# A change to a kernel

A Trainium2 kernel in raw Bass. Each change is traced through the code before it is run; then its result is given, and at the end why.

## The inputs

From the reference program:

~~~python
kernel_name = 'mk_conv_attn_hybrid_d4_conv_nchw128_r4_6cc230'
~~~

The reference program's inputs, by name, type and shape:

~~~text
x: float32 [32, 32, 16, 16]
L0_conv_g: float32 [32]
L0_conv_w_qkv: float32 [384, 32]
L0_conv_mem_kv: float32 [2, 4, 32, 4]
L0_conv_w_out: float32 [32, 128]
L0_conv_b_out: float32 [32]
L1_conv_weight_comp: float32 [32, 169]
L1_conv_kpe: float32 [1, 1, 51, 51]
L2_attn_v_matrix: float32 [4, 8, 1, 32, 32]
L2_attn_q_matrix: float32 [4, 8, 1, 32, 32]
L2_ffn_router_w: float32 [32, 8]
L2_ffn_router_b: float32 [8]
L2_ffn_expert_w: float32 [8, 32, 32]
L2_ffn_expert_b: float32 [8, 32]
L3_attn_Wq: float32 [32, 32]
L3_attn_bq: float32 [32]
L3_attn_Wk: float32 [32, 32]
L3_attn_bk: float32 [32]
L3_attn_Wv: float32 [32, 32]
L3_attn_bv: float32 [32]
L3_attn_Wu: float32 [32, 64]
L3_attn_bu: float32 [64]
L3_attn_pos_w: float32 [1023]
L3_attn_ln_gamma: float32 [64]
L3_attn_ln_beta: float32 [64]
L3_attn_Wf: float32 [64, 32]
L3_attn_bf: float32 [32]
L3_ffn_ffn_w1: float32 [33, 19, 32, 128]
L3_ffn_ffn_b1: float32 [33, 19, 128]
L3_ffn_ffn_w2: float32 [33, 19, 128, 32]
L3_ffn_ffn_b2: float32 [33, 19, 32]
L3_ffn_wq: float32 [33, 19, 32, 32]
L3_ffn_wk: float32 [33, 19, 32, 32]
L3_ffn_wv: float32 [33, 19, 32, 32]
L3_ffn_wo: float32 [33, 19, 32, 32]
L3_ffn_attn_mask: bool [33, 19]
L3_ffn_ffn_mask: bool [33, 19]
~~~

## The kernel

This version passes the check below. Parts that the changes do not touch are left out, as marked.

~~~python
import concourse.bass as bass
import numpy as np
from concourse import mybir
from contextlib import ExitStack
F32 = mybir.dt.float32
BF16 = mybir.dt.bfloat16
I32 = mybir.dt.int32
ALU = mybir.AluOpType
ACT = mybir.ActivationFunctionType
AXX = mybir.AxisListType.X
B, C, H, W = 32, 32, 16, 16
N = H * W
J, G = 4, 8
S = N // 128
COLS = G * N
CH = 512
NCH = COLS // CH
# ... lines 18 to 27 left out
E = 8
AH, AHD = 4, 8
NB, NOPS, HID = 33, 19, 128
# ... lines 31 to 33 left out
EPS_GN, EPS_T, EPS_A = 1e-5, 1e-5, 1e-3
# ... lines 35 to 38 left out
        mm = pe.matmul(m.ps[32 * q:32 * q + 32, bank, 0:NQ], m.gather[:, g, :],
                       sq[:, g * N + q * NQ:g * N + (q + 1) * NQ], start=first, stop=final)
    return mm
SPREAD_SETS = ((0, 0, G // 2), (4, G // 2, G))
BANKS_FREE = NCH // 2
# ... lines 44 to 47 left out
    for bank, g0, g1 in SPREAD_SETS:
# ... lines 49 to 54 left out
def spread_chunk(m, k):
    bank, g0, g1 = SPREAD_SETS[k // BANKS_FREE]
# ... lines 57 to 60 left out
def keep_busy(pe, m, bank, n, what=None):
    t = m.lasting if what is None else what
    for _ in range(n):
        pe.matmul(m.ps[:, bank, :], t[:, 0:128], t[:, 0:CH], start=True, stop=True)
def token_norm(m, sem, name, parts, outs, eps, mean_w, gamma=None, ready=None):
# ... lines 66 to 75 left out
    ps = m.ps
# ... lines 77 to 86 left out
        for half in range(2):
# ... lines 88 to 94 left out
        for half in range(2):
# ... lines 96 to 108 left out
        for half in range(2):
# ... lines 110 to 140 left out
    norm = Mem()
    norm.pe, norm.dve, norm.act, norm.done = run_pe, run_dve, run_act, scaled
    norm.shifted = shifted
    return norm
def linear_attention(nc, m, sem, d):
    ps = m.ps
# ... lines 147 to 196 left out
    added = sem("la_added")
# ... lines 198 to 211 left out
    with nc.Block() as block:
        @block.tensor
        def _(pe):
# ... lines 215 to 302 left out
            pe.transpose(ps[:, 4, 0:64].bitcast(BF16), m.kparts[:, :, :].rearrange("p j r -> p (j r)"),
                         m.identb[:, :]).then_inc(turned, 1)
            pe.wait_ge(memexp_done, 1)
            pe.transpose(ps[0:MEM, 5, 0:128], m.kem[:, :], m.ident[:, :]).then_inc(mem_ready, 1)
# ... lines 307 to 343 left out
        def _(dve):
            own = sem("la_dve")
            for g in range(G):
                c = slice(g * N, (g + 1) * N)
                dve.tensor_scalar(m.z[:, c], m.x[:, c], m.bag[:, 2 * g:2 * g + 1], m.inv8[:, g:g + 1],
                                  ALU.subtract, ALU.mult).then_inc(z_made, 1)
            dve.wait_ge(z_made, G)
            for g in range(BY_ACT, G):
                c = slice(g * N, (g + 1) * N)
                dve.tensor_tensor(m.tmpB[:, c], m.z[:, c], m.z[:, c], ALU.mult).then_inc(squared_v, 1)
            dve.wait_ge(m.early_loaded, 16)
            dve.tensor_reduce(m.small[:, 0:1], m.memk[:, :], AXX, ALU.max).then_inc(own, 1)
# ... lines 356 to 362 left out
            dve.reciprocal(m.rstd[:, 0:NQ], m.rstd[:, NQ:2 * NQ]).then_inc(inv_ready, 1)
# ... lines 364 to 369 left out
            for k in range(NCH):
                c = slice(k * CH, (k + 1) * CH)
                dve.wait_ge(spread, k // BANKS_FREE + 1)
                dve.tensor_tensor(by_quarter(xn[:, c]), by_quarter(m.z[:, c]), spread_chunk(m, k),
                                  ALU.mult).then_inc(xn_ready, 1)
            for w in range(UN):
# ... lines 376 to 378 left out
                dve.tensor_reduce(m.kmax[:, b:b + 2], ps[:, j, :].rearrange("p (a n) -> p a n", a=2),
                                  AXX, ALU.max).then_inc(kmax_ready, 1)
# ... lines 381 to 387 left out
            def subtract_maxima(u):
                dve.tensor_reduce(by_head(q_stat(m.qmax, u)), q_bank(u), AXX, ALU.max).then_inc(qmax_ready, 1)
                dve.wait_ge(qmax_ready, u + 1)
                dve.tensor_tensor(q_unit(u), q_bank(u),
                                  by_head(q_stat(m.qmax, u)).unsqueeze(3).broadcast_to([128, J, HEADS, DH]),
                                  ALU.subtract).then_inc(qsub_done, 1)
            def invert_sums(u):
                dve.wait_ge(qexp_done, u + 1)
                dve.tensor_reduce(by_head(q_stat(m.qsum, u)), q_unit(u), AXX, ALU.add).then_inc(qsum_ready, 1)
                dve.wait_ge(qsum_ready, u + 1)
                dve.reciprocal(q_stat(m.qinv, u), q_stat(m.qsum, u)).then_inc(qinv_ready, 1)
            def sum_context(n):
                bank, b0, b1 = W2_BANKS[n]
                dve.wait_ge(w2_ready, n + 1)
                dve.tensor_tensor(m.w2sum[:, b0:b1, :], ps[:, bank, 0:(b1 - b0) * 33].rearrange("p (b c) -> p b c", c=33),
                                  m.kmem[:, b0:b1, :], ALU.add).then_inc(w2_summed, 1)
# ... lines 404 to 425 left out
            dve.reciprocal(m.ksum[:, :].unsqueeze(2), m.w2sum[:, :, C:C + 1]).then_inc(kinv_ready, 1)
# ... lines 427 to 429 left out
            dve.tensor_tensor(m.w2[:, :, :], m.w2sum[:, :, 0:C],
                              m.ksum[:, :, None].broadcast_to([128, B, C]), ALU.mult).then_inc(w2_scaled, 1)
            for k in range(NCH):
                c = slice(k * CH, (k + 1) * CH)
                dve.wait_ge(out_ready, k + 1)
                dve.scalar_tensor_tensor(m.x[:, c], ps[:, k, :], m.bout[:, 0:1], m.x[:, c],
                                         ALU.add, ALU.add).then_inc(added, 1)
        @block.scalar
        def _(act):
# ... lines 439 to 445 left out
            act.activation(m.kem[:, :], m.memk[:, :], ACT.Exp, bias=m.small[:, 1:2]).then_inc(memexp_done, 1)
            def copy_values(u):
                i = u % RND
                act.activation(m.vtok1[u][:, :, :, 0:C],
                               ps[:, 4:8, i * 128:(i + 1) * 128].rearrange("p j (h c) -> p j h c", h=HEADS),
                               ACT.Copy).then_inc(v_copied, 1)
            def key_exponentials(r, a):
                act.activation(ek[:, RND * r:RND * (r + 1), 2 * a:2 * a + 2, :].rearrange("p u j d -> p j u d"),
                               ps[:, 4 + 2 * a:6 + 2 * a, :].rearrange("p j (u d) -> p j u d", u=RND),
                               ACT.Exp).then_inc(kexp_done, 1)
            def query_exponentials(u):
                act.wait_ge(qsub_done, u + 1)
                act.activation(qt[:, u, :, :], qt[:, u, :, :], ACT.Exp).then_inc(qexp_done, 1)
            def copy_queries(u):
                g, s = divmod(u, S)
                act.wait_ge(qt_ready, u + 1)
                act.activation(qf[:, :, :].rearrange("p (j g) n -> p j g n", j=J)[:, :, g, s * 128:(s + 1) * 128],
                               ps[:, 7 - u % 2, :].rearrange("p (j n) -> p j n", j=J), ACT.Copy).then_inc(qt_copied, 1)
# ... lines 464 to 468 left out
            act.activation(m.kfac[:, :], m.kmax[:, :], ACT.Exp, bias=m.small[:, 0:1], scale=-1.0).then_inc(f_done, 1)
# ... lines 470 to 495 left out
        def _(sp):
# ... lines 497 to 506 left out
            for half, dst in enumerate((m.bl, m.br)):
                for q in range(8):
                    src = bass.AP(tensor=m.scratch_w.tensor, offset=m.scratch_w.offset + (q + half) * (2 * R + 1),
                                  ap=[[1, W], [CLASSES * (2 * R + 1), C], [1, W]])
                    sp.dma_start(dst[16 * q:16 * q + 16, :, :], src).then_inc(m.loaded_classes, 16)
        @block.gpsimd
        def _(pool):
            built = sem("la_pool")
            pool.wait_ge(m.lasting_loaded, 16 * 2)
            pool.tensor_copy(m.identb[:, :], m.ident[:, :]).then_inc(built, 1)
# ... lines 517 to 523 left out
            for q, (lo, hi) in enumerate(CLASS_SPANS):
                n = hi - lo + 1
                pool.tensor_copy(m.wclass[:, :, R - hi:R - lo + 1],
                                 wc[:, CLASS0:CLASS0 + CLASSES, CLASS0 + q:CLASS0 + q + 1]
                                 .broadcast_to([C, CLASSES, n])).then_inc(classes, 1)
# ... lines 529 to 535 left out
            pool.tensor_tensor(left, km, part[0], ALU.subtract).then_inc(parts, 1)
# ... lines 537 to 539 left out
            pool.tensor_tensor(part[2], left, part[1], ALU.subtract).then_inc(parts, 1)
            pool.wait_ge(f_done, 1)
            pool.wait_ge(w2mem_copied, 1)
            for half in range(2):
                g = slice(half * G // 2, (half + 1) * G // 2)
                pool.tensor_tensor(m.kmem[:, half * B // 2:(half + 1) * B // 2, :].rearrange("p (g j) c -> p g j c", j=J),
                                   m.kfac[:, :].rearrange("p (j g) -> p g j", j=J)[:, g, :].unsqueeze(3)
                                   .broadcast_to([128, G // 2, J, 33]),
                                   m.w2mem[:, None, None, :].broadcast_to([128, G // 2, J, 33]),
                                   ALU.mult).then_inc(memterm, 1)
            for u in range(UN):
                pool.wait_ge(qinv_ready, u + 1)
                pool.tensor_tensor(q_unit(u), q_unit(u), by_head(q_stat(m.qinv, u)).unsqueeze(3)
                                   .broadcast_to([128, J, HEADS, DH]), ALU.mult).then_inc(qnorm_done, 1)
def peripheral_convolution(nc, m, sem, d):
    ps = m.ps
    zt = m.tmpA
# ... lines 557 to 562 left out
    turned = sem("cv_turned")
    turned_copied = sem("cv_turned_copied")
    made = sem("cv_made")
# ... lines 566 to 573 stand in the diff
    norm = second_norm(m, sem, d)
    order = [(t, by_act) for i in range(HR) for t, by_act in ((i, False), (HR + i, True), (H + i, False))]
    made_by = [[n for n, (_, by_act) in enumerate(order) if by_act == who] for who in (True, False)]
    def source(t):
        return (1, t) if t < HR else (0, t - HR)
# ... lines 579 to 592 stand in the diff
            norm.sp(sp)
            sp.wait_ge(turned_copied, 1)
            last = d.pos_w.shape[0] - 1
# ... lines 596 to 613 stand in the diff
            pe.matmul(ps[:, 4, :], m.exchange[:, :], m.kmat_rev[:, :, :].rearrange("p s n -> p (s n)"),
                      start=True, stop=True).then_inc(turned, 1)
            keep_busy(pe, m, 7, 5)
            for q in range(NCH):
                pe.wait_ge(norm.done, 2 * (q + 1))
                for i in range(4):
                    t = 4 * q + i
                    mm = pe.transpose(ps[:, q, i * 128:(i + 1) * 128], m.z[:, t * 128:(t + 1) * 128], m.ident[:, :])
                mm.then_inc(yt_ready, 1)
            pe.wait_ge(norm.cast, 6)
            pe.wait_ge(norm.left, 4)
# ... lines 625 to 633 left out
                mm.then_inc(t_ready, 1)
            for n in range(NT - 4, NT):
                wait_tile(pe, n)
# ... lines 637 to 642 stand in the diff
                for step, half in (("own", 0), ("shared", 0), ("shared", 1), ("own", 1)):
                    for cc in range(4):
                        c = 4 * ci + cc
                        o = ps[32 * cc:32 * cc + 32, (4 + ci) % 8, 0:N]
# ... lines 647 to 649 left out
                            rhs = T[:, first:first + H, :].rearrange("p y (c x) -> p y c x", c=C)[:, :, c, :]
                            mm = pe.matmul(o, lhsT, rhs, start=(half == 0), stop=(half == 1))
                        else:
# ... lines 653 to 660 stand in the diff
            for q in range(NCH):
                act.wait_ge(yt_ready, q + 1)
                act.activation(zt[:, :].rearrange("p (s g x) -> p g s x", s=S, g=G)[:, 2 * q:2 * q + 2],
                               ps[:, q, :].rearrange("p (g s x) -> p g s x", g=2, s=S),
                               ACT.Copy).then_inc(yt_copied, 1)
# ... lines 666 to 681 stand in the diff
            for spent in m.spent[0]:
                pool.sem_clear(spent)
        @block.vector
        def _(dve):
            norm.dve(dve)
# ... lines 687 to 689 left out
            for w in made_by[1]:
# ... lines 691 to 693 left out
                dve.tensor_tensor(T[:, t, :].rearrange("p (c x) -> p c x", c=C),
                                  ps[:, w % 4, :].rearrange("p (c x) -> p c x", c=C),
                                  m.kmat[:, half, None, y * W:(y + 1) * W].broadcast_to([128, C, W]),
                                  ALU.add).then_inc(t_copied_v, 1)
# ... lines 698 to 707 stand in the diff
    HALVES = range(2)
    def pair(name):
        return [sem(f"lt_{name}_{hf}") for hf in HALVES]
# ... lines 711 to 727 left out
    added = sem("lt_added")
# ... lines 729 to 737 left out
    def spread(dve, dst, src):
        return dve.tensor_tensor(dst.rearrange("p g (j c) -> p g j c", j=J),
                                 src.unsqueeze(2).broadcast_to([128, GH, J, 32]),
                                 m.blkone[:, :].rearrange("p (j c) -> p j c", j=J).unsqueeze(1)
                                 .broadcast_to([128, GH, J, 32]), ALU.mult)
    norm = token_norm(m, sem, "ln1", [m.x], [m.z], EPS_T, m.blkmean)
    with nc.Block() as block:
        @block.tensor
        def _(pe):
            norm.pe(pe)
            for q in range(NCH):
                pe.wait_ge(norm.done, max(q + 1, BANKS_FREE))
                for i in range(4):
                    t = 4 * q + i
                    mm = pe.transpose(ps[:, q, i * 128:(i + 1) * 128], m.z[:, t * 128:(t + 1) * 128], m.ident[:, :])
# ... lines 753 to 828 left out
        def _(dve):
            norm.dve(dve)
            for hf in HALVES:
                dve.wait_ge(g_ready[hf], 1)
                dve.tensor_tensor(half(gbd, hf), by_batch(ps[:, 5 + 2 * hf, :]),
                                  m.blkone[:, None, :].broadcast_to([128, GH, 128]), ALU.mult).then_inc(g_masked[hf], 1)
            def mixed(L, hf):
# ... lines 836 to 838 left out
                dve.scalar_tensor_tensor(half(m.amat, hf), by_batch(bank_mw(hf)), 1.0 / (N * ZHEADS),
                                         m.ident32[:, None, :].broadcast_to([128, GH, 32]),
                                         ALU.mult, ALU.add).then_inc(a_made[hf], 1)
# ... lines 842 to 859 left out
            for k in range(NCH):
                c = slice(k * CH, (k + 1) * CH)
                dve.wait_ge(out_ready, k + 1)
                dve.tensor_tensor(m.x[:, c], m.x[:, c], ps[:, (2, 3, 4, 6)[k], :], ALU.add).then_inc(added, 1)
        @block.scalar
        def _(act):
            norm.act(act)
            for q in range(NCH):
                act.wait_ge(zt_ready, q + 1)
                act.activation(zt[:, q * CH:(q + 1) * CH], ps[:, q, :], ACT.Copy).then_inc(zt_copied, 1)
            def copy_projected(L, hf):
                for q in range(NCH // 2 * hf, NCH // 2 * hf + NCH // 2):
                    act.wait_ge(p_ready[hf], NCH // 2 * L + q % (NCH // 2) + 1)
                    act.activation(m.pmat[:, 2 * q:2 * q + 2, :].rearrange("p g d -> p (g d)"), ps[:, q, :],
                                   ACT.Copy).then_inc(p_copied[hf], 1)
            def copy_right(L, hf):
                if L < LAYERS - 1:
                    act.wait_ge(r_ready[hf], L + 1)
                    act.activation(half(m.rmat, hf), by_batch(bank_rg(hf)), ACT.Copy).then_inc(r_copied[hf], 1)
                act.wait_ge(wt_ready[hf], L + 1)
                act.activation(half(m.wt, hf), by_batch(bank_mw(hf)), ACT.Copy).then_inc(wt_copied[hf], 1)
# ... lines 881 to 888 left out
def mixture_of_experts(nc, m, sem):
    ps = m.ps
    z = m.z
# ... lines 892 to 897 stand in the diff
    gt_ready = sem("me_gt_ready")
    gt_copied = sem("me_gt_copied")
    gate_ready = sem("me_gate_ready")
    gated = sem("me_gated")
    out_ready = sem("me_out_ready")
    added = sem("me_added")
# ... lines 904 to 911 stand in the diff
        def _(pe):
# ... lines 913 to 939 stand in the diff
                k, grp, _ = steps_of[J * q]
                if grp == 0:
                    if k >= 2:
                        pe.wait_ge(added, k - 1)
                    for i in range(3):
                        pe.matmul(ps[:, 6 + k % 2, :], m.ebbd[:, i, :], m.gt[:, k * CH:(k + 1) * CH],
                                  start=(i == 0), stop=False)
                pe.wait_ge(gated, J * (q + 1))
                for j in range(J):
                    mm = pe.matmul(ps[32 * j:32 * j + 32, 6 + k % 2, :], m.ew4[:, grp, :], m.gz[:, (J * q + j) % GZ, :],
                                   start=False, stop=(grp == 1))
                mm.then_inc(out_ready, 1)
        @block.sync
        def _(sp):
            sp.wait_ge(norm.done, NCH)
# ... lines 955 to 957 left out
        def add(dve, k):
            c = slice(k * CH, (k + 1) * CH)
            dve.wait_ge(out_ready, 2 * (k + 1))
            dve.tensor_tensor(m.x[:, c], m.x[:, c], ps[:, 6 + k % 2, :], ALU.add).then_inc(added, 1)
        @block.vector
        def _(dve):
            norm.dve(dve)
            n = 0
            def step(ins):
                nonlocal n
# ... lines 968 to 1005 stand in the diff
                dve.wait_ge(gate_ready, w + 1)
                if w >= GZ and w % J == 0:
                    dve.wait_ge(out_ready, (w - GZ) // J + 1)
                dve.tensor_tensor(m.gz[:, w % GZ, :], m.zrep[:, j, k * CH:(k + 1) * CH], ps[:, w % GATE_BANKS, :],
                                  ALU.mult).then_inc(gated, 1)
                if w % E == E - 1 and k >= 1:
                    add(dve, k - 1)
            add(dve, NCH - 1)
# ... lines 1014 to 1025 stand in the diff
            pool.memset(m.gparts[:, :, 3, :], 0.0).then_inc(parts_made, 1)
            for spent in m.spent[2]:
                pool.sem_clear(spent)
def squared_attention(nc, m, sem):
    ps = m.ps
    z = m.z
    vm = m.vm
    vtok = m.tmpA
    exact = [m.tmpB, m.rstd]
# ... lines 1035 to 1055 left out
    def rows_of(j):
        return slice(32 * j, 32 * j + 32)
    def diagonal(u):
        return m.att[:, u % SLOTS, :, :].rearrange("p k (d n) -> p k d n", n=128)[:, :, 0::2, :]
    norm = token_norm(m, sem, "ln3", [m.x], [m.z], EPS_T, m.blkmean)
    with nc.Block() as block:
        @block.tensor
        def _(pe):
            norm.pe(pe)
            for x in range(2):
                for k in range(NCH):
                    if x == 0:
                        pe.wait_ge(norm.done, max(k + 1, BANKS_FREE))
# ... lines 1069 to 1077 left out
            def scores(u0):
# ... lines 1079 to 1086 left out
                for s in range(S):
                    at = g * N + s * 128
                    for u in (u0, u0 + 1):
                        for k in range(2):
                            rows = rows_of(2 * order[u][2] + k)
# ... lines 1092 to 1126 left out
        def _(dve):
# ... lines 1128 to 1133 left out
            def copy_out(g):
                dve.wait_ge(pv_ready, UG * (g + 1))
                dve.tensor_copy(m.sapa[:, :, g * N:(g + 1) * N],
                                ps[:, 6 + g % 2, :].rearrange("p (i n) -> p i n", i=2)).then_inc(pv_copied, 1)
# ... lines 1138 to 1140 left out
            for k in range(NCH):
                dve.wait_ge(v_ready, k + 1)
                dve.tensor_tensor(vtok[:, k * CH:(k + 1) * CH].rearrange("p (a d) -> p a d", d=32),
                                  ps[:, NCH + k, :].rearrange("p (a d) -> p a d", d=32),
                                  m.bv[:, None, :].broadcast_to([128, 16, 32]), ALU.add).then_inc(v_biased, 1)
# ... lines 1146 to 1162 left out
        def _(act):
# ... lines 1164 to 1180 left out
            def spread_values(first, end):
                act.wait_ge(v_done, end)
                t = slice(4 * J * first, 4 * J * end)
                for h in range(AH):
                    c = slice(AHD * h, AHD * (h + 1))
                    act.activation(vm[:, t, h, c], vtok[:, first * CH:end * CH].rearrange("p (t d) -> p t d", d=32)[:, :, c],
                                   ACT.Copy).then_inc(v_spread, 1)
# ... lines 1188 to 1208 left out
    norm = token_norm(m, sem, "sa_norm", [m.sa, m.pa], [m.sa, m.pa], EPS_A, m.blkmean64, gamma)
# ... lines 1210 to 1214 left out
    both = ((1, m.pa), (0, m.sa))
    last_norm = token_norm(m, sem, "ln4", [m.x], [m.h], EPS_T, m.blkmean,
                           ready=lambda eng, k: eng.wait_ge(summed, NCH + k + 1))
    def run_pe(pe):
        norm.pe(pe)
        for w, (i, _) in enumerate(both):
            pe.wait_ge(norm.done, 2 * BANKS_FREE if w == 0 else 2 * NCH)
# ... lines 1222 to 1231 left out
    def run_dve(dve, first):
        norm.dve(dve)
        for w, (i, part) in enumerate(both):
            for k in range(NCH):
                c = slice(k * CH, (k + 1) * CH)
                dve.wait_ge(norm.shifted, 2 * k + i + 1)
                dve.wait_ge(u_ready, NCH * w + k + 1)
                dve.scalar_tensor_tensor(part[:, c], ps[:, 4 * w + k, :], m.bu[:, i:i + 1], part[:, c],
                                         ALU.add, ALU.mult).then_inc(gated, 1)
        for k in range(NCH):
            c = slice(k * CH, (k + 1) * CH)
            dve.tensor_tensor(m.x[:, c], m.x[:, c], z[:, c], ALU.add).then_inc(summed, 1)
        for k in range(NCH):
# ... lines 1245 to 1247 left out
            dve.tensor_tensor(m.x[:, c], m.x[:, c], m.tmpB[:, c], ALU.add).then_inc(summed, 1)
# ... lines 1249 to 1257 left out
    gate.pe, gate.dve, gate.act, gate.done = run_pe, run_dve, run_act, last_norm.done
    m.gate = gate
def next_codes(dve, m, made, prod, n=0):
# ... lines 1261 to 1263 left out
    dve.tensor_reduce(m.nextcode[:, :], prod.rearrange("a s o -> a o s"), AXX, ALU.max).then_inc(made, 1)
    dve.wait_ge(made, n + 2)
    dve.scalar_tensor_tensor(m.nextcode[:, :], m.revop[:, :], float(SPAN), m.nextcode[:, :],
                             ALU.mult, ALU.add).then_inc(made, 1)
    dve.wait_ge(made, n + 3)
    return n + 3
def routed_blocks(nc, m, sem):
    ps = m.ps
# ... lines 1272 to 1280 left out
    added = sem("rb_added")
# ... lines 1282 to 1291 left out
    for p in range(2):
        sets.append({name: sem(f"rb{p}_{name}") for name in NAMES})
# ... lines 1294 to 1299 left out
    def state(eng, name, regs, p):
        eng.wait_ge(go[name], 1)
        eng.reg_load(regs, m.state[0:1, 4 * p:4 * p + 3])
        eng.sem_clear(go[name])
    def running(eng, regs):
        return eng.snap(regs[0]) < NB
    def in_turns(eng, regs, body, turns=2, first=0):
# ... lines 1307 to 1318 left out
    def wait_relu(eng, sg, r):
        if r in RELU_A:
            eng.wait_ge(sg["relu_a"], RELU_A.index(r) + 1)
        else:
            eng.wait_ge(sg["relu_v"], RELU_V.index(r) + 1)
    def registers(eng, name):
        return [eng.alloc_register(f"{name}_{r}") for r in ("step", "op", "code")]
    with nc.Block() as block:
        @block.sync
        def _(sp):
            regs = registers(sp, "sp")
            sp.dma_start(m.atab[:, :], m.d_atab).then_inc(tables, 16)
            def body(p):
# ... lines 1332 to 1336 left out
                with sp.If(sp.snap(regs[2]) > 1):
                    sp.dma_start(m.wsm[p].rearrange("d k (j c) -> d k j c", j=J),
                                 row(m.d_small)[0].rearrange("d (k c) -> d k c", k=4)[:, :, None, :]
                                 .broadcast_to([C, 4, J, C])).then_inc(sg["matrices"], 16)
# ... lines 1341 to 1443 left out
                    pe.sem_inc(old["through"], 1)
# ... lines 1445 to 1515 left out
                    pe.sem_inc(old["through"], 1)
# ... lines 1517 to 1615 left out
                act.sem_inc(sg["through"], 1)
            gate.act(act)
            act.activation(m.warm[:, :], m.eps[0:1, 0:1], ACT.Exp)
            act.sem_inc(sets[1]["through"], 1)
# ... lines 1620 to 1623 left out
        def _(pool):
# ... lines 1625 to 1627 left out
            def body(p):
                sg, old = sets[p], sets[1 - p]
                def split(g):
# ... lines 1631 to 1637 left out
                    pool.tensor_tensor(m.left[:, :, :], mx, part[0], ALU.subtract).then_inc(sg["parts"], 1)
# ... lines 1639 to 1641 left out
                    pool.tensor_tensor(part[2], m.left[:, :, :], part[1], ALU.subtract).then_inc(sg["parts"], 1)
# ... lines 1643 to 1665 left out
        def _(dve):
            regs = registers(dve, "dve")
            def choose(p, again=True, row=None, read=None):
                n = 0
                def step(ins):
                    nonlocal n
                    ins.then_inc(ctl, 1)
                    n += 1
                    dve.wait_ge(ctl, n)
# ... lines 1675 to 1688 left out
                st = m.state[:, 4 * p:4 * p + 3]
                dve.tensor_scalar(st[:, 1:2], m.packed[:, :], 2, 31, ALU.logical_shift_right,
                                  ALU.bitwise_and).then_inc(ctl, 1)
                dve.tensor_scalar(st[:, 2:3], m.packed[:, :], 3, None, ALU.bitwise_and).then_inc(ctl, 1)
# ... lines 1693 to 1696 left out
                dve.tensor_scalar(m.lim[:, :], st[:, 0:1], -128.0, float(SPAN - 1 - 128), ALU.mult,
                                  ALU.add).then_inc(ctl, 1)
# ... lines 1699 to 1703 left out
            def body(p):
                sg = sets[p]
                def attention():
# ... lines 1707 to 1711 left out
                    def maximum(g, h_):
                        a = pair(h_)[0]
                        dve.wait_ge(sg["s_ready"], scored(g, h_))
                        dve.tensor_reduce(m.mx[:, g, 2 * a:2 * a + 4], ps[:, a:a + 2, :].rearrange("p i (s m) -> p (i s) m", s=S),
                                          AXX, ALU.max).then_inc(sg["max_done"], 1)
# ... lines 1717 to 1719 left out
                    def invert(g):
                        dve.wait_ge(sg["y_kept"], g + 1)
                        dve.reciprocal(m.yz[:, g, N:2 * N], m.yz[:, g, N:2 * N]).then_inc(sg["inv_done"], 1)
# ... lines 1723 to 1759 left out
                dve.sem_inc(sg["through"], 1)
            def first_choice():
                dve.wait_ge(gate.done, 1)
                choose(0, again=False)
            gate.dve(dve, first_choice)
            dve.sem_inc(sets[1]["through"], 1)
            state(dve, "dve", regs, 0)
            in_turns(dve, regs, body)
            dve.wait_ge(gate.done, NCH)
            dve.wait_ge(finished, 1)
            for k in range(NCH):
                c = slice(k * CH, (k + 1) * CH)
                dve.tensor_tensor(m.x[:, c], m.x[:, c], h[:, c], ALU.add).then_inc(added, 1)
def place(nc, m, ctx):
    def sb(name, shape, dt=F32):
        return ctx.enter_context(nc.sbuf_tensor(name, shape, dt))
    m.ps = ctx.enter_context(nc.psum_tensor("ps", [128, 8, CH], F32))
# ... lines 1777 to 1781 left out
    m.tmpA = sb("tmpA", [128, COLS])
    m.tmpB, m.rstd = Q_[:, 0:COLS], Q_[:, COLS:2 * COLS]
# ... lines 1784 to 1817 left out
    m.co = view(3 * r + 4608, "", [C // 4, N])
# ... lines 1819 to 1834 left out
    m.lg = view(at, "", [nl]); at += nl
    m.elg = view(at, "", [nl]); at += nl
    m.key = view(at, "", [nl]); at += nl
    m.one1 = view(at, "", [nl]); at += nl
    m.sel2 = view(at, "", [nl]); at += nl
    m.gparts = view(at, "", [G * S, 4, 32], BF16); at += G * S * 64
    m.stat = view(at, "", [4, G * S * J]); at += 4 * G * S * J
    m.gt = view(at, "", [COLS], BF16); at += COLS // 2
# ... lines 1843 to 1852 left out
    m.sel = view(3 * r, "", [G, 128], BF16)
# ... lines 1854 to 1871 left out
     m.bet, m.bu, m.bf, m.bqk, m.wqkbd, m.wvbd, m.rwbd, m.wubd, m.wfbd, revop, revstep, m.hcol) = packed(
# ... lines 1873 to 1877 left out
    m.identb = sb("identb", [128, 128], BF16)
# ... lines 1879 to 1895 left out
    m.wclass = view(COLS + 512, "", [CLASSES, 2 * R + 1], base=Q_)[0:C]
# ... lines 1897 to 1905 left out
    at = COLS + 12 * N + 6 * CH + 2 * N
# ... lines 1907 to 1922 left out
    m.codes = view(COLS + 1024, "", [NB + 1, NOPS], base=P_)[0:1]
# ... lines 1924 to 1931 left out
def load_first(nc, m, sem, d):
# ... lines 1933 to 1938 left out
    shift = sem("gn0_shift")
    cleared = sem("gn0_cleared")
    with nc.Block() as block:
# ... lines 1942 to 1948 stand in the diff
            for k in range(NCH):
                sp.dma_start(m.x[:, k * CH:(k + 1) * CH].rearrange("p (g n) -> p g n", g=2),
                             src[:, 2 * k:2 * k + 2, :]).then_inc(x_loaded[k], 16)
# ... lines 1952 to 1957 left out
        def _(pool):
            pool.memset(m.tmpA[:, 0:CH], 0.0).then_inc(cleared, 1)
# ... lines 1960 to 1970 left out
        def _(dve):
# ... lines 1972 to 1979 left out
            dve.reciprocal(m.inv8[:, :], m.std8[:, :]).then_inc(inv, 1)
# ... lines 1981 to 1984 left out
def second_norm(m, sem, d):
# ... lines 1986 to 1989 left out
    done = sem("gn1_done")
# ... lines 1991 to 1998 left out
    def run_dve(dve):
# ... lines 2000 to 2005 left out
        dve.reciprocal(m.inv8[:, :], m.std8[:, :]).then_inc(inv, 1)
        dve.wait_ge(inv, 1)
        dve.wait_ge(moments, G)
        for g in range(G):
            c = slice(g * N, (g + 1) * N)
            dve.tensor_scalar(m.z[:, c], m.x[:, c], m.bag[:, 2 * g:2 * g + 1], m.inv8[:, g:g + 1],
                              ALU.subtract, ALU.mult).then_inc(done, 1)
    def run_act(act):
        for s, t in enumerate((m.ol, m.orr)):
            act.activation(m.onehot[s][:, :], t[:, :], ACT.Copy).then_inc(cast, 1)
        act.wait_ge(m.loaded_classes, 16 * 16)
        for s in range(2):
            act.activation(m.bparts[s][:, 0, :], rest[s], ACT.Copy).then_inc(cast, 1)
        act.wait_ge(moments, G)
        act.activation(m.std8[:, :], m.bag[:, 1:2 * G:2], ACT.Sqrt, bias=m.eps[:, 0:1]).then_inc(std, 1)
        for s in range(2):
            act.wait_ge(left, s + 1)
            act.activation(m.bparts[s][:, 1, :], rest[s], ACT.Copy).then_inc(cast, 1)
    def run_pool(pool):
        pool.wait_ge(m.loaded_classes, 16 * 16)
        for s in range(2):
            pool.wait_ge(cast, s + 3)
            pool.tensor_tensor(rest[s], rest[s], m.bparts[s][:, 0, :], ALU.subtract).then_inc(left, 1)
        for s in range(2):
            pool.wait_ge(cast, s + 5)
            pool.tensor_tensor(m.bparts[s][:, 2, :], rest[s], m.bparts[s][:, 1, :], ALU.subtract).then_inc(left, 1)
    norm = Mem()
    norm.sp, norm.dve, norm.act, norm.pool = run_sp, run_dve, run_act, run_pool
    norm.done, norm.cast, norm.left = done, cast, left
    return norm
def prepare(dve, m, made):
    n = 0
    def step(ins):
        nonlocal n
        ins.then_inc(made, 1)
        n += 1
        dve.wait_ge(made, n)
# ... lines 2043 to 2045 left out
    for i in range(3):
        step(dve.tensor_copy(m.ebpart[:, i, :], m.ebrep[:, :]))
        step(dve.tensor_tensor(m.ebrep[:, :], m.ebrep[:, :], m.ebpart[:, i, :], ALU.subtract))
        step(dve.tensor_tensor(m.ebbd[:, i, :].rearrange("p (j c) -> p j c", j=J),
                               m.ebpart[:, i, None, :].broadcast_to([128, J, C]),
                               m.jmask[:, :, None].broadcast_to([128, J, C]), ALU.mult))
    step(dve.tensor_copy(m.sele[:, :, :], m.sele32[:, :, :]))
    step(dve.tensor_copy(m.wt[:, :, :], m.ident32[:, None, :].broadcast_to([128, G, 32])))
# ... lines 2054 to 2058 left out
    step(dve.scalar_tensor_tensor(cd, m.maskf[:, :], 3.0, cd, ALU.mult, ALU.add))
    step(dve.scalar_tensor_tensor(cd, m.maskaf[:, :], -2.0, cd, ALU.mult, ALU.add))
    bc = [1, NB + 1, NOPS]
    base = m.base[:, :, :]
    step(dve.tensor_scalar(m.ro[:, :], m.revop[:, :], 4.0, float(SPAN - 1 - TOP * 4 - TOP * 128), ALU.mult, ALU.add))
    step(dve.tensor_scalar(m.rs[:, :], m.revstep[:, :], 128.0, None, ALU.mult))
    step(dve.tensor_tensor(base, m.rs[:, :].unsqueeze(2).broadcast_to(bc), m.ro[:, None, :].broadcast_to(bc), ALU.add))
    step(dve.tensor_tensor(base, base, m.codes[:, :, :], ALU.subtract))
    step(dve.scalar_tensor_tensor(m.codes[:, :, :], m.codes[:, :, :], 0.5, base, ALU.is_gt, ALU.mult))
    next_codes(dve, m, made, base, n)
def conv_attn_hybrid(nc, d):
    m = Mem()
# ... lines 2071 to 2077 stand in the diff
        m.tables_loaded = ctx.enter_context(nc.semaphore("tables_loaded"))
        m.early_loaded = ctx.enter_context(nc.semaphore("early_loaded"))
        m.lasting_loaded = ctx.enter_context(nc.semaphore("lasting_loaded"))
# ... lines 2081 to 2086 left out
            def sem(name):
                sems.append(stack.enter_context(nc.semaphore(name)))
                return sems[-1]
            return sem
        early = ctx.enter_context(ExitStack())
        sem = held(early)
# ... lines 2093 to 2097 left out
        sem = held(middle)
# ... lines 2099 to 2102 left out
        sem = held(late)
        linear_transformer(nc, m, sem)
        m.spent.append(list(sems))
        sem = held(ctx)
# ... lines 2107 to 2112 left out
def constants():
# ... lines 2114 to 2116 left out
    out = {"ident": np.eye(128, dtype=f),
# ... lines 2118 to 2121 left out
           "rank": np.broadcast_to(np.arange(E, 0, -1), (128, E)).astype(f),
# ... lines 2123 to 2138 left out
    sel = (r[:, None] // 3 == np.arange(G))[:, :, None] & np.ones(128, bool)
    sel = np.where(sel, np.uint16(0xBF80), np.uint16(0)).reshape(128, -1).view(f)
# ... lines 2141 to 2149 left out
def kernel(**inputs):
# ... lines 2151 to 2162 left out
    def rows(t, n=128):
# ... lines 2164 to 2174 left out
    lasting = [c["ident"], c["blkone"], c["causal"], c["headmask"].reshape(128, -1), c["ident32"], c["rank"],
               c["jmask"], rows(a["L2_ffn_router_b"]), np.tile(eb, (128 // E, 1)), rows(a["L3_attn_bv"]),
# ... lines 2177 to 2212 left out
~~~

## The check

Each version is built for the chip and then run in the instruction-level simulator with its race detector on. The run must end, and the outputs must be finite and agree with the reference within bounds. A version can fail by a data race, a semaphore race, a deadlock, NaN or inf, wrong values, a read of memory that it has not written, or a refusal by the build. The simulator fills memory that was never written with NaN and refuses most reads of bytes that still belong to an earlier tile.

## Change 1, to the kernel above

~~~diff
--- before.py
+++ after.py
@@ -566,8 +566,10 @@
     rel_loaded = sem("cv_rel_loaded")
     out_ready = sem("cv_out_ready")
     out_copied = sem("cv_out_copied")
-    out_stored = [sem(f"cv_out_stored_{h}") for h in range(2)]
-    out_loaded = sem("cv_out_loaded")
+    token_ready = sem("cv_token_ready")
+    token_copied_a = sem("cv_token_copied_a")
+    token_copied_v = sem("cv_token_copied_v")
+    back_ready = sem("cv_back_ready")
     added = sem("cv_added")
     HR = H // S
     NT = H + HR
@@ -579,14 +581,15 @@
     def wait_tile(eng, n):
         who = 0 if order[n][1] else 1
         eng.wait_ge((t_copied_a, t_copied_v)[who], made_by[who].index(n) + 1)
-    def store(eng, h, cc):
-        dst = m.scratch_x.rearrange("b (ci cc) n -> cc b ci n", cc=4)[cc]
-        eng.dma_start(dst[:, 4 * h:4 * h + 4, :], m.co[32 * cc:32 * cc + 32, 4 * h:4 * h + 4, :])\
-            .then_inc(out_stored[h], 16)
-    def reload(eng, h, j):
-        eng.dma_start(m.tmpB[32 * j + 16 * h:32 * j + 16 * h + 16, :].rearrange("p (g n) -> p g n", g=G),
-                      m.scratch_x.rearrange("(g j) c n -> j c g n", j=J)[j][16 * h:16 * h + 16])\
-            .then_inc(out_loaded, 16)
+    LAST = C // 4 - 1
+    token = m.z[:, 0:COLS].rearrange("p (s b c) -> p s b c", s=S, b=B)
+    def token_part(ci, s):
+        return token[:, s, :, 4 * ci:4 * ci + 4]
+    def token_half(ci, s):
+        bank = 4 if ci == LAST and s == 1 else (4 + ci) % 8
+        return ps[:, bank, N + s * 128:N + (s + 1) * 128]
+    def by_image(t):
+        return t.rearrange("p (cc b) -> p b cc", cc=4)
     with nc.Block() as block:
         @block.sync
         def _(sp):
@@ -596,18 +599,6 @@
             for s in range(S):
                 sp.dma_start(m.relt[:, s, :], toeplitz_rows(d.pos_w, last - (N - 1) - 128 * s - 127, 1,
                                                             (128, [[1, N]]))).then_inc(rel_loaded, 16)
-            sp.wait_ge(out_copied, 4)
-            for cc in range(4):
-                store(sp, 0, cc)
-            sp.wait_ge(out_stored[0], 4 * 16)
-            for j in range(J):
-                reload(sp, 0, j)
-            sp.wait_ge(out_copied, 8)
-            for cc in range(2):
-                store(sp, 1, cc)
-            sp.wait_ge(out_stored[1], 4 * 16)
-            for j in range(2):
-                reload(sp, 1, j)
         @block.tensor
         def _(pe):
             pe.wait_ge(m.loaded_kpe, 16 * S * HR)
@@ -637,6 +628,13 @@
             pe.wait_ge(rel_loaded, 16 * S)
             pe.matmul(ps[:, 5, :], m.exchange[:, :], m.relt[:, :, :].rearrange("p s n -> p (s n)"),
                       start=True, stop=True).then_inc(turned, 1)
+            def tokens_in_rows(ci):
+                pe.wait_ge(out_copied, ci + 1)
+                if ci == LAST:
+                    pe.wait_ge(token_copied_a, 1)
+                for s in range(S):
+                    mm = pe.transpose(token_half(ci, s), m.co[:, ci, s * 128:(s + 1) * 128], m.ident[:, :])
+                mm.then_inc(token_ready, 1)
             for ci in range(C // 4):
                 if ci == 1:
                     pe.wait_ge(turned_copied, 2)
@@ -653,8 +651,18 @@
                             cols = slice(half * HR * W, (half + 1) * HR * W)
                             pe.matmul(o[:, cols], lhsT, m.kmat[:, half, cols], start=False, stop=False)
                 mm.then_inc(out_ready, 1)
-            pe.wait_ge(out_copied, 1)
-            keep_busy(pe, m, 4, 11)
+                if ci >= 1:
+                    tokens_in_rows(ci - 1)
+            tokens_in_rows(LAST)
+            pe.wait_ge(token_copied_a, LAST + 1)
+            pe.wait_ge(token_copied_v, 1)
+            for k in range(NCH):
+                for i in range(4):
+                    g, s = 2 * k + i // 2, i % 2
+                    rows = token[:, s, J * g:J * g + J, :].rearrange("p j c -> p (j c)")
+                    mm = pe.transpose(ps[:, 4 + k, i * 128:(i + 1) * 128], rows, m.ident[:, :])
+                mm.then_inc(back_ready, 1)
+            keep_busy(pe, m, 3, 2)
         @block.scalar
         def _(act):
             norm.act(act)
@@ -666,16 +674,21 @@
             for w in made_by[0]:
                 act.wait_ge(t_ready, w + 1)
                 act.activation(T[:, order[w][0], :], ps[:, w % 4, :], ACT.Copy).then_inc(t_copied_a, 1)
-            for ci in range(C // 4):
+            def copy_out(ci):
                 act.wait_ge(out_ready, ci + 1)
                 act.activation(m.co[:, ci, :], ps[:, (4 + ci) % 8, 0:N],
                                ACT.Copy).then_inc(out_copied, 1)
-            act.wait_ge(out_copied, 8)
-            for cc in range(2, 4):
-                store(act, 1, cc)
-            act.wait_ge(out_stored[1], 4 * 16)
-            for j in range(2, J):
-                reload(act, 1, j)
+            copy_out(0)
+            for ci in range(C // 4):
+                if ci < LAST:
+                    copy_out(ci + 1)
+                act.wait_ge(token_ready, ci + 1)
+                if ci < LAST:
+                    act.activation(token[:, :, :, 4 * ci:4 * ci + 4],
+                                   ps[:, (4 + ci) % 8, N:2 * N].rearrange("p (s cc b) -> p s b cc", s=S, cc=4),
+                                   ACT.Copy).then_inc(token_copied_a, 1)
+                else:
+                    act.activation(token_part(ci, 0), by_image(token_half(ci, 0)), ACT.Copy).then_inc(token_copied_a, 1)
         @block.gpsimd
         def _(pool):
             norm.pool(pool)
@@ -698,10 +711,12 @@
             dve.wait_ge(turned, 2)
             dve.tensor_copy(m.relt[:, :, :].rearrange("p s n -> p (s n)"), ps[:, 5, :]).then_inc(turned_copied, 1)
             prepare(dve, m, made)
-            dve.wait_ge(out_loaded, 8 * 16)
+            dve.wait_ge(token_ready, LAST + 1)
+            dve.tensor_copy(token_part(LAST, 1), by_image(token_half(LAST, 1))).then_inc(token_copied_v, 1)
             for k in range(NCH):
                 c = slice(k * CH, (k + 1) * CH)
-                dve.tensor_tensor(m.x[:, c], m.x[:, c], m.tmpB[:, c], ALU.add).then_inc(added, 1)
+                dve.wait_ge(back_ready, k + 1)
+                dve.tensor_tensor(m.x[:, c], m.x[:, c], ps[:, 4 + k, :], ALU.add).then_inc(added, 1)
 def linear_transformer(nc, m, sem):
     ps = m.ps
     zt = m.tmpA
@@ -892,6 +907,7 @@
     NT = G * S * J
     logits_ready = sem("me_logits_ready")
     steps = sem("me_steps")
+    differences = sem("me_differences")
     exp_done = sem("me_exp_done")
     parts_made = sem("me_parts_made")
     repeated = sem("me_repeated")
@@ -904,8 +920,11 @@
     GATE_BANKS, GZ = 6, 8
     steps_of = [(k, grp, j) for k in range(NCH) for grp in range(E // 4) for j in range(J)]
     NW = len(steps_of)
-    def lots(t):
-        return t.rearrange("p (t e) -> p t e", e=E)
+    HT = NT // 2
+    def lots(t, half):
+        return t.rearrange("p (t e) -> p t e", e=E)[:, half * HT:(half + 1) * HT]
+    def turned_gates(half):
+        return ps[:, (1, 7)[half], :].bitcast(BF16)
     norm = token_norm(m, sem, "ln2", [m.x], [m.z], EPS_T, m.blkmean)
     with nc.Block() as block:
         @block.tensor
@@ -913,27 +932,32 @@
             norm.pe(pe)
             for t in range(G * S):
                 if t % 4 == 0:
-                    pe.wait_ge(norm.done, max(t // 4 + 1, BANKS_FREE))
-                mm = pe.matmul(ps[:, 0, t * 32:(t + 1) * 32], z[:, t * 128:(t + 1) * 128], m.rwbd[:, :],
+                    pe.wait_ge(norm.done, BANKS_FREE if t < 8 else NCH)
+                half = t // (G * S // 2)
+                mm = pe.matmul(ps[:, (0, 5)[half], t % 8 * 32:t % 8 * 32 + 32], z[:, t * 128:(t + 1) * 128], m.rwbd[:, :],
                                start=True, stop=True)
-            mm.then_inc(logits_ready, 1)
-            keep_busy(pe, m, 7, 14)
-            pe.wait_ge(parts_made, 4)
-            gt_ps = ps[:, 1:3, :].rearrange("p a n -> p (a n)").bitcast(BF16)
-            for t in range(G * S):
-                mm = pe.transpose(gt_ps[:, t * 128:(t + 1) * 128], m.gparts[:, t, :, :].rearrange("p a e -> p (a e)"),
-                                  m.identb[:, :])
                 if t % 8 == 7:
-                    mm.then_inc(gt_ready, 1)
-            pe.wait_ge(gt_copied, 2)
+                    mm.then_inc(logits_ready, 1)
+            def turn_gates(half):
+                pe.wait_ge(parts_made, 3 * half + 4)
+                for t in range(8 * half, 8 * half + 8):
+                    mm = pe.transpose(turned_gates(half)[:, t % 8 * 128:(t % 8 + 1) * 128],
+                                      m.gparts[:, t, :, :].rearrange("p a e -> p (a e)"), m.identb[:, :])
+                mm.then_inc(gt_ready, 1)
             def gate(w):
                 k, grp, j = steps_of[w]
                 if w >= GATE_BANKS:
                     pe.wait_ge(gated, w - GATE_BANKS + 1)
+                if w % J == 0 and grp == 0:
+                    pe.wait_ge(gt_copied, k // 2 + 1)
                 pe.matmul(ps[:, w % GATE_BANKS, :], m.sele[:, 2 * j + grp, :],
                           m.gt[:, k * CH:(k + 1) * CH], start=True, stop=True).then_inc(gate_ready, 1)
+            keep_busy(pe, m, 6, 5)
+            turn_gates(0)
             for w in range(J):
                 gate(w)
+            keep_busy(pe, m, 6, 6)
+            turn_gates(1)
             for q in range(NW // J):
                 for w in range(J * (q + 1), min(J * (q + 2), NW)):
                     gate(w)
@@ -968,38 +992,46 @@
                 ins.then_inc(steps, 1)
                 n += 1
                 dve.wait_ge(steps, n)
-            l, k, one, sel = (lots(t) for t in (m.lg, m.key, m.one1, m.sel2))
-            bc = [128, NT, E]
-            st = m.stat
-            dve.wait_ge(logits_ready, 1)
-            step(dve.tensor_tensor(l, lots(ps[:, 0, :]), m.rb[:, None, :].broadcast_to(bc), ALU.add))
-            step(dve.tensor_reduce(st[:, 0, :], l, AXX, ALU.max))
-            rank = m.rank[:, None, :].broadcast_to(bc)
-            step(dve.tensor_tensor(l, l, st[:, 0, :].unsqueeze(2).broadcast_to(bc), ALU.subtract))
-            step(dve.scalar_tensor_tensor(k, l, 0.0, rank, ALU.is_ge, ALU.mult))
-            step(dve.tensor_reduce(st[:, 1, :], k, AXX, ALU.max))
-            step(dve.tensor_tensor(one, k, st[:, 1, :].unsqueeze(2).broadcast_to(bc), ALU.is_equal))
-            step(dve.scalar_tensor_tensor(k, one, -3.0e38, l, ALU.mult, ALU.add))
-            step(dve.tensor_reduce(st[:, 3, :], k, AXX, ALU.max))
-            step(dve.tensor_tensor(k, k, st[:, 3, :].unsqueeze(2).broadcast_to(bc), ALU.is_ge))
-            step(dve.tensor_tensor(k, k, rank, ALU.mult))
-            step(dve.tensor_reduce(st[:, 1, :], k, AXX, ALU.max))
-            step(dve.tensor_tensor(sel, k, st[:, 1, :].unsqueeze(2).broadcast_to(bc), ALU.is_equal))
-            step(dve.tensor_tensor(sel, sel, one, ALU.add))
-            dve.wait_ge(exp_done, 1)
-            step(dve.tensor_tensor(sel, sel, lots(m.elg), ALU.mult))
-            step(dve.tensor_reduce(st[:, 1, :], sel, AXX, ALU.add))
-            step(dve.reciprocal(st[:, 2, :], st[:, 1, :]))
-            step(dve.tensor_tensor(sel, sel, st[:, 2, :].unsqueeze(2).broadcast_to(bc), ALU.mult))
-            g4 = m.sel2[:, :].rearrange("p (t e) -> p t e", t=G * S)
-            r4 = m.key[:, :].rearrange("p (t e) -> p t e", t=G * S)
-            dve.tensor_copy(m.gparts[:, :, 0, :], g4).then_inc(parts_made, 1)
-            dve.wait_ge(parts_made, 2)
-            step(dve.tensor_tensor(r4, g4, m.gparts[:, :, 0, :], ALU.subtract))
-            dve.tensor_copy(m.gparts[:, :, 1, :], r4).then_inc(parts_made, 1)
-            dve.wait_ge(parts_made, 3)
-            step(dve.tensor_tensor(r4, r4, m.gparts[:, :, 1, :], ALU.subtract))
-            dve.tensor_copy(m.gparts[:, :, 2, :], r4).then_inc(parts_made, 1)
+            bc = [128, HT, E]
+            def choose_experts(half):
+                l, k, one, sel = (lots(t, half) for t in (m.lg, m.key, m.one1, m.sel2))
+                most, place, share, second = (m.stat[:, i, half * HT:(half + 1) * HT] for i in range(4))
+                rank = m.rank[:, None, :].broadcast_to(bc)
+                def over(t):
+                    return t.unsqueeze(2).broadcast_to(bc)
+                dve.wait_ge(logits_ready, half + 1)
+                step(dve.tensor_tensor(l, ps[:, (0, 5)[half], 0:HT * E].rearrange("p (t e) -> p t e", e=E),
+                                       m.rb[:, None, :].broadcast_to(bc), ALU.add))
+                step(dve.tensor_reduce(most, l, AXX, ALU.max))
+                dve.tensor_tensor(l, l, over(most), ALU.subtract).then_inc(differences, 1)
+                dve.wait_ge(differences, half + 1)
+                step(dve.scalar_tensor_tensor(k, l, 0.0, rank, ALU.is_ge, ALU.mult))
+                step(dve.tensor_reduce(place, k, AXX, ALU.max))
+                step(dve.tensor_tensor(one, k, over(place), ALU.is_equal))
+                step(dve.scalar_tensor_tensor(k, one, -3.0e38, l, ALU.mult, ALU.add))
+                step(dve.tensor_reduce(second, k, AXX, ALU.max))
+                step(dve.tensor_tensor(k, k, over(second), ALU.is_ge))
+                step(dve.tensor_tensor(k, k, rank, ALU.mult))
+                step(dve.tensor_reduce(place, k, AXX, ALU.max))
+                step(dve.tensor_tensor(sel, k, over(place), ALU.is_equal))
+                step(dve.tensor_tensor(sel, sel, one, ALU.add))
+                dve.wait_ge(exp_done, half + 1)
+                step(dve.tensor_tensor(sel, sel, lots(m.elg, half), ALU.mult))
+                step(dve.tensor_reduce(place, sel, AXX, ALU.add))
+                step(dve.reciprocal(share, place))
+                step(dve.tensor_tensor(sel, sel, over(share), ALU.mult))
+                tiles = slice(8 * half, 8 * half + 8)
+                g4 = m.sel2[:, :].rearrange("p (t e) -> p t e", t=G * S)[:, tiles]
+                r4 = m.key[:, :].rearrange("p (t e) -> p t e", t=G * S)[:, tiles]
+                dve.tensor_copy(m.gparts[:, tiles, 0, :], g4).then_inc(parts_made, 1)
+                dve.wait_ge(parts_made, 3 * half + 2)
+                step(dve.tensor_tensor(r4, g4, m.gparts[:, tiles, 0, :], ALU.subtract))
+                dve.tensor_copy(m.gparts[:, tiles, 1, :], r4).then_inc(parts_made, 1)
+                dve.wait_ge(parts_made, 3 * half + 3)
+                step(dve.tensor_tensor(r4, r4, m.gparts[:, tiles, 1, :], ALU.subtract))
+                dve.tensor_copy(m.gparts[:, tiles, 2, :], r4).then_inc(parts_made, 1)
+            for half in range(2):
+                choose_experts(half)
             dve.wait_ge(repeated, 16 * J * 4)
             for w in range(NW):
                 k, grp, j = steps_of[w]
@@ -1014,12 +1046,12 @@
         @block.scalar
         def _(act):
             norm.act(act)
-            act.wait_ge(steps, 3)
-            act.activation(m.elg[:, :], m.lg[:, :], ACT.Exp).then_inc(exp_done, 1)
-            gt_ps = ps[:, 1:3, :].rearrange("p a n -> p (a n)").bitcast(BF16)
-            for h in range(2):
-                act.wait_ge(gt_ready, h + 1)
-                act.activation(m.gt[:, h * 1024:(h + 1) * 1024], gt_ps[:, h * 1024:(h + 1) * 1024],
+            for half in range(2):
+                act.wait_ge(differences, half + 1)
+                act.activation(lots(m.elg, half), lots(m.lg, half), ACT.Exp).then_inc(exp_done, 1)
+            for half in range(2):
+                act.wait_ge(gt_ready, half + 1)
+                act.activation(m.gt[:, half * 1024:(half + 1) * 1024], turned_gates(half),
                                ACT.Copy).then_inc(gt_copied, 1)
         @block.gpsimd
         def _(pool):
@@ -1942,7 +1974,7 @@
         @block.tensor
         def _(pe):
             pe.wait_ge(cleared, 1)
-            keep_busy(pe, m, 7, 8, m.tmpA)
+            keep_busy(pe, m, 7, 6, m.tmpA)
         @block.sync
         def _(sp):
             src = d.x.rearrange("(g j) c n -> (j c) g n", j=J)
@@ -2071,7 +2103,6 @@
     with ExitStack() as ctx:
         place(nc, m, ctx)
         m.scratch_w = nc.dram_tensor("scratch_w", [C, CLASSES, 2 * R + 1], F32, kind="Internal").ap()
-        m.scratch_x = nc.dram_tensor("scratch_x", [B, C, N], F32, kind="Internal").ap()
         m.d_out = d.out
         m.d_atab = d.atab
         m.d_small, m.d_w1, m.d_w2, m.d_b1, m.d_b2 = d.small4, d.w1, d.w2, d.b1, d.b2
~~~

### Trace

1. Hunks in order.
 - Convolution semaphores: `out_stored`, `out_loaded` go; `token_ready`, `token_copied_a`, `token_copied_v`, `back_ready` come.
 - `store`/`reload` go; `token` (a view of `m.z`), `token_half`, `by_image` come.
 - SP loses its DRAM round trip.
 - PE gains `tokens_in_rows`, transposes back into banks 4–7, and busy work in bank 3.
 - ACT interleaves `copy_out` with token copies.
 - DVE copies one token half, then adds `ps[:, 4 + k, :]` to `m.x`.
 - Experts: new semaphore `differences`; `lots` takes a half; gates turn in banks 1 and 7; logits go to banks 0 and 5; PE, DVE and ACT work by halves.
 - `load_first` does 6 busy matmuls instead of 8; `scratch_x` is dropped.

2. Convolution layout. Is the channel and image order right? The removed store took `m.co` partition 32cc+b, index ci, as image b, channel 4ci+cc. The transpose gives tokens on partitions and columns (cc b). `by_image` yields (b, cc), written to `token[:, s, :, 4*ci:4*ci+4]`, which is the same channel. The return takes images 4g..4g+3, giving partitions (j c); for k=1, i=3 that is g=3, s=1, columns 384:512, matching `m.x` column 3·256+128. The order holds, and the eight ci fill all 2048 columns.

3. Convolution banks. Outputs use (4+ci)%8: 4,5,6,7,0,1,2,3, columns 0:256; token halves use columns 256:512.
 - First: `tokens_in_rows(0)` waits `out_copied` 1, so ACT has left bank 4.
 - Middle: ci=4 in bank 0 waits `out_copied` 5. Meanwhile ACT reads bank 1 or the previous token bank, both different.
 - Last: bank 3 takes s=0 and bank 4 takes s=1, after `token_copied_a` 1. ACT then reads bank 3 and DVE bank 4.
 The transposes may clear has_written bits bank-wide, but each output group there has finished. The banks close.

4. The return. Can PE overwrite a token bank still being read, or read `m.z` early? `pe.wait_ge(token_copied_a, LAST + 1)` is 8, and all eight ACT increments exist (ci=0..7); `token_copied_v` 1 covers DVE. Both precede the writes to banks 4–7 and the busy work in bank 3. DVE reads bank 4+k after `back_ready` k+1, while PE is on a later bank. Closed.

5. Can the convolution deadlock? ACT runs copy_out 0 and 1, then waits `token_ready` 1. PE reaches that after the ci=1 matmuls, needing only `out_copied` 1. ACT's copy_out(2) needs `out_ready` 3, and PE computes ci=2 after `tokens_in_rows(0)`. At the end copy_out(7) precedes the wait for `token_ready` 7, and `tokens_in_rows(7)` needs `out_copied` 8. No cycle. The old `m.z` contents were read by earlier PE transposes, and ACT's overwrite follows `token_ready`. Whether a `prepare` scratch tile shares `m.z` depends on omitted placement lines.

6. Expert logits. For t<8, `norm.done` 2 covers z columns 0:1024 and frees banks 0–3, as the wait elsewhere for `BANKS_FREE` implies; t≥8 waits for 4, freeing bank 5. Each half writes 8·32=256 columns and DVE reads HT·E=32·8=256. `logits_ready` rises at t=7 and t=15. Sizes agree.

7. Expert counts. `parts_made`: the memset gives 1, each half 3. DVE waits 2, 3, then 5, 6; PE waits 4, then 7. Wait 2 cannot pass without the memset, since DVE has added only 1. `differences` rises once per half before ACT's Exp, and `lg` of that half is not rewritten afterwards. ACT does both Exps before the first gate copy; the second needs `logits_ready` 2, issued before PE blocks, so nothing cycles.

8. Bank 1: gates turned for half 0 lie there, and gate(1) writes it. gate(0) has w%J==0 and grp==0, so it waits `gt_copied` 1, and PE order carries that to gate(1). Bank 5: gate(5) follows `turn_gates(1)`, which waits `parts_made` 7, after DVE read the second logits. Both close.

9. Bank 7: `turned_gates(1)` is `ps[:, 7, :]`. ACT reads it after `gt_ready` 2 and then raises `gt_copied` to 2. The next PE writer is `pe.matmul(ps[:, 6 + k % 2, :], m.ebbd[:, i, :], ...)` with k=1. Does PE wait for `gt_copied` 2 first?
 - The wait is `gt_copied, k // 2 + 1`, met at w=0 (k=0: 1), w=8 (k=1: 1), w=16 (k=2: 2), w=24 (k=3: 2).
 - The loop issues gates 4–7 at q=0, 8–11 at q=1, 12–15 at q=2, 16–19 at q=3.
 - At q=2, `steps_of[8]` is k=1, grp=0. `if k >= 2` skips the wait on `added`, so the matmul writes bank 7 at once.
 gate(16) with the wait for 2 comes one trip later.

10. Could another path order it? Before that write PE has waited `gated` up to 10 (gate(15)), all DVE increments. DVE's gating waits on `repeated`, `gate_ready` and, from w=8, `out_ready`; no printed wait there is on `gt_copied`. ACT's second copy feeds only `gt_copied`, and no printed wait before the write asks for 2. In the old code `pe.wait_ge(gt_copied, 2)` stood ahead of every gate, and it is removed. So ACT's read of bank 7 and PE's write at q=2 are unordered. The Trainium skill's PSUM page says two engines in one bank and quadrant at once collide, and that the hardware does not arbitrate.

11. By time, ACT's copy probably ends before q=2, since several DVE multiplies lie between, so values would likely stay right; a detector that looks for ordering should still report the pair. k=3 in bank 7 is safe after gate(16) and `added` 2. The removed `scratch_x` has no reader left in the convolution.

12. Weighing: layout, counts and convolution banks close, and no cycle appears. The one fault is the bank 7 pair, present on every schedule as a missing order even where timing hides it. The forecast is a data race; the remaining doubt is whether the detector credits an early second increment at the wait for 1.

Verdict before the run: it fails with a data race (chance of passing: 17 in 100).

### Result

The version failed with a data race.

~~~text
PsumBankConflict: PSUM bank conflict (core 0): PE WRITE(ps) and the earlier Activation READ(ps) both use PSUM bank 7, partitions 0-31, and nothing orders them: the earlier instruction is Activation instruction #154 and engine PE is only synchronized with Activation instructions through #153.
Prior Instruction I-3022 : ACT Activation wait:S[me_gt_ready]>=2 out=[dt.bfloat16@R_set+8704:[[65536, 128], [1, 1024]]] in=[dt.bfloat16@ps_set+7168:[[8192, 128], [1, 1024]], 0, 1, 0] func=ActivationFunctionType.Copy  update:S[me_gt_copied]++1
Current Instruction I-2715 :  PE Matmult out=[dt.float32@ps_set+3584:[[4096, 128], [1, 512]]] in=[dt.bfloat16@R_set+8192:[[65536, 128], [1, 512]], dt.bfloat16@ebbd_set:[[384, 128], [1, 128]]] start_tensor_calc=True stop_tensor_calc=False tile_size=(128, 128) tile_position=(0, 0) 
~~~

## Trying a fix

Steps 9 and 10 found it: I-3022 is ACT's bank 7 copy raising `me_gt_copied` to 2; I-2715 is PE's first `m.ebbd` matmul at k=1. PE holds only count 1, hence #153 against #154. PE must wait for 2 before that write.

~~~diff
--- before.py
+++ after.py
@@ -964,4 +964,6 @@
                 k, grp, _ = steps_of[J * q]
                 if grp == 0:
+                    if k == 1:
+                        pe.wait_ge(gt_copied, 2)
                     if k >= 2:
                         pe.wait_ge(added, k - 1)
~~~

The new wait stands before the first bank 7 write of k=1, so ACT's read is ordered before it; k=3 follows in PE order. ACT's second copy needs only `gt_ready` 2, raised before the loop, so no cycle arises. The early wait for 1 stays sound because the second increment follows the first on ACT. No count or space changes. The remaining risk is a fault in later code that the first one hid. Chance of passing: 88 in 100.

The patched version passed the check.

The run confirms that the added wait closes the bank 7 pair, and the check found no second fault behind it; the patched version was not run on a chip. The patch cures the fault. It gives up one overlap: PE's k=1 `m.ebbd` matmuls can no longer start beside ACT's second gate copy. The `k // 2 + 1` waits stay, so gates 8 to 15 may still be issued before that copy.

## Why change 1 failed

Two engines must be kept apart on one PSUM bank and quadrant. The rule comes from the message ("nothing orders them") and the Trainium skill's PSUM page.

Before the change, the turned gates lay in banks 1 and 2, and `pe.wait_ge(gt_copied, 2)` stood ahead of every gate, so bank 7 was safe.

A chip is harmed only if the write starts before the read has ended; several DVE multiplies stand between them, so that is unlikely (not run).

The trace in hindsight. The forecast was right, and step 9 decided it. Step 4 has one false phrase: "while PE is on a later bank" fails at k=3, where DVE reads bank 7 and PE goes on to `keep_busy(pe, m, 3, 2)`, bank 3; the banks still differ. Step 11's view that the copy ends before q=2 is a timing guess. Step 2's answer about order is borne out by the patched version, and step 12's doubt about the detector is settled by the first result; the scratch question of step 5 rested on left-out lines, and the patched version passes.

To carry over. When a change splits one wait for all copies into per-half waits and moves a buffer to another PSUM bank, find the next writer of that bank and check that it is ordered after the copy of that half, by its own engine's wait or through another engine, and not just after the first copy.
